# A change to a kernel

A Trainium2 kernel in Tile. Each change is traced through the code before it is run; then its result is given, and at the end why.

## The inputs

From the reference program:

~~~python
kernel_name = 'mk_conv_preact_d2_conv_nchw256_7c378b'
~~~

The reference program's inputs, by name, type and shape:

~~~text
x: float32 [2, 256, 64, 64]
L0_conv_gamma: float32 [256]
L0_conv_beta: float32 [256]
L0_conv_W_in: float32 [1024, 256]
L0_conv_conv_w: float32 [512, 1, 4]
L0_conv_conv_b: float32 [512]
L0_conv_W_xp: float32 [48, 512]
L0_conv_W_dt: float32 [512, 16]
L0_conv_b_dt: float32 [512]
L0_conv_A_log: float32 [512, 16]
L0_conv_D: float32 [512]
L0_conv_W_out: float32 [256, 512]
L0_conv_W1: float32 [1024, 256]
L0_conv_b1: float32 [1024]
L0_conv_W2: float32 [256, 1024]
L0_conv_b2: float32 [256]
L1_conv_qkv_w: float32 [768, 256]
L1_conv_qkv_b: float32 [768]
~~~

## The kernel

This version passes the check below. Parts that the changes do not touch are left out, as marked.

~~~python
import heapq
import itertools
import math
from contextlib import ExitStack
import concourse.bass as bass
import concourse.tile as tile
from concourse import mybir
from concourse._compat import with_exitstack
from concourse.masks import make_identity
F32 = mybir.dt.float32
F32R = mybir.dt.float32r
AF = mybir.ActivationFunctionType
ALU = mybir.AluOpType
AX = mybir.AxisListType
PSUM = bass.MemoryType.PSUM
DRAM = bass.MemoryType.DRAM
P = 128
T = 512
GROUP = 8
HEADS = 8
D = 32
# ... lines 22 to 28 stand in the diff
    out += [small.tile([P, 2], F32, name=f"gn_sc{k}") for k in range(KC)]
# ... lines 30 to 51 stand in the diff
        self.now = 0
        self.waiting = []
    def start(self, slot, gen):
        self.waiting.append([slot, gen])
    def run(self):
        for entry in list(self.waiting):
            if entry[0] <= self.now:
                try:
                    entry[0] = self.now + (next(entry[1]) or 1)
# ... lines 61 to 66 stand in the diff
        self.bufs, self.free = bufs, free
        self.asked = 0
        self.given = []
class Buf:
    def __init__(self, ring=None, parts=1, tile=None):
        self.ring, self.parts, self.tile = ring, parts, tile
        self.left, self.free, self.given = 0, 0.0, False
    def __getitem__(self, part):
        return (self, part)
class Plan:
    HANDOVER = {"PE": 0.22, "ACT": 0.12, "DVE": 0.12, "POOL": 0.12, "SP": 0.2}
    AGAIN = {"PE": 0.0, "ACT": 0.13, "DVE": 0.2, "POOL": 0.13, "SP": 0.0}
    TABLE = 1.4
    TABLES = {"exp": "natural_log_exp_and_others", "gelu": "gelu_and_others", "silu": "silu_and_others"}
    class Task:
        pass
    def __init__(self, nc):
        self.nc = nc
        self.tasks = []
        self.writer, self.readers = {}, {}
    @staticmethod
    def keys(items):
        for item in items:
            if isinstance(item, Buf):
                for part in range(item.parts):
                    yield item, part
            else:
                yield item
    def add(self, engine, due, cost, emit, reads=(), writes=(), tables=(), lands=0.0):
        if engine == "SP" and due < 32:
            cost = min(cost, 0.8)
        task = Plan.Task()
        task.engine, task.due, task.cost, task.emit = engine, due, cost, emit
        task.tables, task.lands, task.at = tables, lands, len(self.tasks)
        deps = set()
        reads, writes = list(self.keys(reads)), list(self.keys(writes))
        for key in reads:
            deps.add(self.writer.get(key))
        for key in writes:
            deps.add(self.writer.get(key))
            deps.update(self.readers.get(key, ()))
        for key in reads:
            self.readers.setdefault(key, []).append(task)
        for key in writes:
# ... lines 111 to 114 left out
        for dep in deps:
            dep.behind.append(task)
        task.bufs = list({id(b): b for b, _ in reads + writes}.values())
# ... lines 118 to 122 left out
        self.tasks.append(task)
    def room(self, task, now):
        taken = {}
        for buf in task.bufs:
# ... lines 127 to 129 left out
            n = taken[ring] = taken.get(ring, -1) + 1
# ... lines 131 to 137 left out
    def order(self):
        waiting = {}
        for task in self.tasks:
            waiting.setdefault(task.engine, [])
            if not task.deps:
                waiting[task.engine].append(task)
# ... lines 144 to 149 left out
        while len(out) < len(self.tasks):
# ... lines 151 to 153 left out
            for engine, tasks in waiting.items():
                if free[engine] > now:
# ... lines 156 to 159 left out
                for task in tasks:
                    if task.ready <= now and task.due <= dues[oldest].due + HORIZON:
                        rank = (task.due + (SWITCH if task.tables and table not in task.tables else 0), task.at)
# ... lines 163 to 168 left out
                out.append(task)
# ... lines 170 to 175 left out
                free[engine] = end
                done = end + task.lands
# ... lines 178 to 180 left out
                for buf in task.new:
                    buf.ring.given.append(buf)
                    buf.given = True
                for buf in task.bufs:
                    buf.left -= 1
                    buf.free = max(buf.free, done + self.HANDOVER[engine])
                    if not buf.left:
                        heapq.heappush(times, buf.free)
                for other in task.behind:
                    other.deps -= 1
                    handover = self.AGAIN if other.engine == engine else self.HANDOVER
                    other.ready = max(other.ready, done + handover[engine])
                    if not other.deps:
                        waiting[other.engine].append(other)
                        heapq.heappush(times, other.ready)
# ... lines 196 to 207 left out
def mamba_stage(ctx, tc, xs, stats_out, consts, w, outs, scratch):
    nc = tc.nc
    ident, gmat, lnmat, eps_t = consts
    IMAGES = len(xs)
    C, L = xs[0].shape
    KC = C // P
# ... lines 214 to 219 left out
    HID = w["W1T"].shape[1]
# ... lines 221 to 228 left out
    wp = ctx.enter_context(tc.tile_pool(name="l0w", bufs=1))
    sb = ctx.enter_context(tc.tile_pool(name="l0s", bufs=2))
    dr = ctx.enter_context(tc.tile_pool(name="l0d", bufs=2, space=DRAM))
    ps = ctx.enter_context(tc.tile_pool(name="l0ps", bufs=2, space=PSUM))
    def ring(name, bufs, n=1, pool=None, rows=P, dtype=F32, free=False):
        return Ring(pool or sb, [rows, T] if n == 1 else [rows, n, T], name, bufs, dtype, free)
    mm = ring("mm", 3, pool=ps, free=True)
# ... lines 236 to 242 left out
    r_da0, r_da1 = ring("da0", 3, pool=sc), ring("da1", 2, pool=ps)
    r_bn, r_dbu1 = ring("bn", 2, pool=ps), ring("dbu1", 2, 2, pool=sc)
    r_h, r_y = ring("h", 5, 2, pool=sc), ring("y", 1, pool=ps)
    r_proj, r_bc = ring("proj", 2), ring("bc", 1, rows=NP, pool=sc)
    r_hid, r_xb = ring("hid", 1, KH), ring("x_back", 1, KC)
    r_gn = Ring(sb, [P, 8], "gn", 2)
    plan = Plan(nc)
    add = plan.add
    def image_tile(x, t):
        return x.rearrange("(k p) l -> p k l", p=P)[:, :, bass.ts(t, T)]
    stats_in = [wp.tile([P, KC, NT, nc.vector.BN_STATS_DIM], F32, name=f"stats_in{b}") for b in range(IMAGES)]
    stats_bufs = [Buf(parts=KC * NT, tile=s) for s in stats_in + stats_out]
    def first(b, t, due):
        xt = Buf(r_h)
        load = lambda: nc.sync.dma_start(xt.tile, image_tile(xs[b], t))
        stats = lambda k: nc.vector.bn_stats(stats_in[b][:, k, t, :], xt.tile[:, k, :])
        if b == 0:
            xt.tile = r_h.make()
            load()
            for k in range(KC):
                stats(k)
            return
        add("SP", due + 8, 0.8, load, [], [xt], lands=3.0)
        for k in range(KC):
            add("DVE", due + 1.5, 0.7, lambda k=k: stats(k), [xt], [stats_bufs[b][k * NT + t]])
    with tc.manual_schedule():
# ... lines 269 to 272 left out
        r_yn.given.append(first_yn)
        nc.sync.dma_start(first_yn.tile, image_tile(xs[0], 0))
    def load_rows(name, src, k):
        t = wp.tile([P, k, src.shape[1]], F32, name=name)
        nc.sync.dma_start(t, src.rearrange("(k p) f -> p k f", p=P))
        return t
    def load_vec(name, src, k):
        t = wp.tile([P, k], F32, name=name)
# ... lines 281 to 284 left out
    conv_w = wp.tile([P, KD, TAPS], F32, name="conv_w")
# ... lines 286 to 290 left out
    neg_a = wp.tile([P, KD, QUAD, NQ], F32, name="neg_a")
# ... lines 292 to 296 left out
    d_vec = load_vec("d_vec", w["D"], KD)
    perm = r_yn.make()[:, 0, 0:P]
    nc.sync.dma_start(perm, w["perm"])
    sum4 = wp.tile([P, PQ], F32, name="sum4")
# ... lines 301 to 303 left out
    nc.scalar.activation(neg_a, neg_a, AF.Exp)
    nc.vector.tensor_scalar_mul(neg_a, neg_a, -1.0)
    diag_d = wp.tile([P, KD, P], F32, name="diag_d")
    for k in range(KD):
        nc.vector.tensor_scalar_mul(diag_d[:, k, :], perm, d_vec[:, k : k + 1])
    taps = wp.tile([P, KD, TAPS, P], F32, name="taps")
# ... lines 310 to 312 left out
    w_dt = wp.tile([NS, 2, DI], F32R, name="w_dt")
    nc.gpsimd.memset(w_dt.bitcast(F32), 0.0)
    pick = wp.tile([NS, NQ, P], F32R, name="pick")
# ... lines 316 to 320 left out
    projs = [wp.tile([NS, T], F32R, name=f"proj{i}") for i in range(2)]
# ... lines 322 to 324 left out
    w_out, w_1, w_2 = (
        wp.tile([P, k, C if name != "w_1" else HID], F32, name=name)
# ... lines 327 to 329 left out
    def load_late():
        nc.sync.dma_start(b_qkv, w["qkv_b"].rearrange("(k p) -> p k", p=P))
        for tile_, name in ((w_out, "W_outT"), (w_1, "W1T"), (w_2, "W2T")):
            nc.sync.dma_start(tile_, w[name].rearrange("(k p) f -> p k f", p=P))
    state = wp.tile([P, IMAGES, KD, QUAD, NQ], F32, name="state")
    nc.vector.memset(state, 0.0)
    halo = wp.tile([P, IMAGES, KD, HALO], F32, name="halo")
# ... lines 337 to 339 left out
    scales = wp.tile([P, IMAGES + 1, KC, 2], F32, name="scales")
    scales_buf = Buf(parts=(IMAGES + 1) * KC, tile=scales)
    stored = [Buf() for _ in range(IMAGES * NT)]
    b_qkv = wp.tile([P, 3 * KC], F32, name="b_qkv")
    def matmul(out, pairs):
        for i, (lhsT, rhs) in enumerate(pairs):
            nc.tensor.matmul(out, lhsT=lhsT, rhs=rhs, start=(i == 0), stop=(i == len(pairs) - 1))
    def group_norm(b, k, due):
        s = Buf(r_gn)
        p1, p2 = Buf(mm), Buf(mm)
# ... lines 350 to 358 left out
        def root():
            nc.scalar.activation(s.tile[:, 5:6], p2.tile[:, 0:1], AF.Ln, bias=eps_t)
            nc.scalar.activation(scales[:, b, k, 1:2], s.tile[:, 5:6], AF.Exp, scale=-0.5)
# ... lines 362 to 366 left out
        add("PE", due, 0.4, lambda: matmul(p1.tile[:, 0:1], [(gmat, s.tile[:, 0:1])]), [s], [p1])
        add("DVE", due + 1, 0.6, spread, [p1], [s])
        add("PE", due - 1.5, 0.4, lambda: matmul(p2.tile[:, 0:1], [(gmat, s.tile[:, 4:5])]), [s], [p2])
        add("ACT", due, 0.6, root, [p2], [s, out], ("exp",))
        add("DVE", due - 7.5, 0.2, shift, [s], [out])
    class Tile:
# ... lines 373 to 375 left out
    def front(i):
# ... lines 377 to 380 left out
        def norm(k):
            y = yn.tile[:, k, :]
            nc.scalar.activation(y, y, AF.Identity, bias=scales[:, b, k, 0:1], scale=scales[:, b, k, 1:2])
# ... lines 384 to 387 left out
        mean = Buf(mm)
        add("PE", due - 40, 1.72, lambda: matmul(mean.tile, [(lnmat, yn.tile[:, k, :]) for k in range(KC)]), [yn], [mean])
        sq = [Buf(r_tmp) for _ in range(KC)]
        var = Buf(mm)
# ... lines 392 to 397 left out
        def rstd():
            nc.scalar.activation(var.tile, var.tile, AF.Ln, bias=eps_t)
            nc.scalar.activation(var.tile, var.tile, AF.Exp, scale=-0.5)
        add("PE", due - 41.5, 1.72, lambda: matmul(var.tile, [(lnmat, s.tile) for s in sq]), sq, [var])
        add("ACT", due - 36.5, 1.19, rstd, [], [var], ("exp",))
        for k in range(KC):
            def scale(k=k):
                y = yn.tile[:, k, :]
                nc.vector.scalar_tensor_tensor(y, y, gamma[:, k : k + 1], var.tile, ALU.mult, ALU.mult)
            def shift(k=k):
                y = yn.tile[:, k, :]
                nc.scalar.activation(y, y, AF.Identity, bias=beta[:, k : k + 1])
            add("DVE", due - 45, 0.66, scale, [var], [yn[k]])
# ... lines 411 to 414 left out
        pp, bc = Buf(mm), Buf(r_bc)
# ... lines 416 to 419 left out
        def halves():
# ... lines 421 to 425 left out
        add("ACT", due - 3, 0.48, lambda: nc.scalar.copy(proj.tile[:NP, :], pp.tile[:NP, :]), [pp], [proj])
        add("ACT", due - 13.5, 0.48, lambda: nc.scalar.copy(bc.tile, pp.tile[:NP, :]), [pp], [bc])
        add("SP", due - 14, 0.4, store_bc, [bc], [d.bc], lands=1.6)
        add("DVE", due - 16, 0.72, halves, [pp, proj], [proj])
# ... lines 430 to 432 left out
    def conv(d, b, k, due):
        px, pc, xm = Buf(mm), Buf(mm), Buf(r_xm, 2)
        h = halo_buf[b * KD + k]
        def project():
            matmul(px.tile, [(w_in[:, c, bass.ts(k, P)], d.yn.tile[:, c, :]) for c in range(KC)])
        def convolve():
            matmul(pc.tile, [(taps[:, k, j, :], xm.tile[:, j : j + T]) for j in range(TAPS)])
        def silu():
            nc.scalar.activation(d.u[k].tile, pc.tile, AF.Silu, bias=conv_b[:, k : k + 1])
        add("PE", due - 10, 1.72, project, [d.yn], [px, xm])
        add("ACT", due - 5, 0.15, lambda: nc.scalar.copy(xm.tile[:, 0:HALO], halo[:, b, k, :]), [h], [xm[0]])
        add("ACT", due + 2, 0.49, lambda: nc.scalar.copy(xm.tile[:, HALO:], px.tile), [px], [xm[1]])
        add("ACT", due + 4, 0.25, lambda: nc.scalar.copy(halo[:, b, k, :], xm.tile[:, T:]), [xm], [h])
        add("PE", due + 4.5, 3.44, convolve, [xm], [pc, d.u[k]])
        add("ACT", due + 0.5, 0.59, silu, [pc], [d.u[k]], ("silu",))
    def softplus(d, k, due):
        pd, dt, lw, w1 = Buf(mm), Buf(r_dt), Buf(r_lw), Buf(r_tmp)
        bias = b_dt[:, k : k + 1]
        d.dt[k], d.dtu[k] = Buf(), Buf()
        def exps():
            nc.scalar.activation(dt.tile, pd.tile, AF.Relu, bias=bias)
            nc.scalar.activation(pd.tile, pd.tile, AF.Abs, bias=bias)
            nc.scalar.activation(pd.tile, pd.tile, AF.Exp, scale=-1.0)
        def logs():
            nc.scalar.activation(lw.tile, pd.tile, AF.Ln, bias=1.0)
            nc.scalar.activation(w1.tile, pd.tile, AF.Identity, bias=1.0)
# ... lines 459 to 463 left out
        add("PE", due - 3.5, 0.5, lambda: matmul(pd.tile, [(w_dt[:, i, bass.ts(k, P)], d.proj.tile) for i in range(2)]), [d.proj], [pd, dt, lw])
# ... lines 465 to 472 left out
    def gate(d, k, due):
        pz, z = Buf(mm), Buf(r_z)
        d.z.append(z)
        def project():
            matmul(pz.tile, [(w_in[:, c, bass.ds(DI + k * P, P)], d.yn.tile[:, c, :]) for c in range(KC)])
        add("PE", due + 7.5, 1.72, project, [d.yn], [pz, z])
        add("ACT", due + 9, 0.5, lambda: nc.scalar.activation(z.tile, pz.tile, AF.Silu), [pz], [z], ("silu",))
    def back(i):
# ... lines 481 to 484 left out
        for m in range(KC):
            po = Buf(mm)
            def project(k, po=po, m=m):
                if k == 0 and b == 0:
                    nc.tensor.matmul(po.tile, lhsT=ident, rhs=yn.tile[:, m, :], start=True, stop=False)
                nc.tensor.matmul(
                    po.tile,
                    lhsT=w_out[:, k, bass.ts(m, P)],
# ... lines 493 to 500 left out
            if b == 0:
                keep = lambda m=m, po=po: nc.scalar.copy(yn.tile[:, m, :], po.tile)
                add("ACT", due + 2 * m + 8.5, 0.49, keep, [po], [yn[m]])
# ... lines 504 to 509 left out
        for f in range(KH):
            ph = Buf(mm)
            def up(f=f, ph=ph):
                matmul(ph.tile, [(w_1[:, c, bass.ts(f, P)], yn.tile[:, c, :]) for c in range(KC)])
            def gelu(f=f, ph=ph):
                nc.scalar.activation(hid.tile[:, f, :], ph.tile, AF.Gelu, bias=b_1[:, f : f + 1])
            add("PE", due + 5 + 1.5 * f + 0.5, 1.72, up, [yn], [ph, hid if f == 0 else hid[f]])
            add("ACT", due + 6 + 1.5 * f - 6.5, 0.59, gelu, [ph], [hid[f]], ("gelu",))
        for m in range(KC):
            acc = Buf(mm)
            def down(f, acc=acc, m=m):
# ... lines 521 to 524 left out
                for f in (f, f + 1):
                    nc.tensor.matmul(
                        acc.tile, lhsT=w_2[:, f, bass.ts(m, P)], rhs=hid.tile[:, f, :], start=False, stop=(f == KH - 1)
# ... lines 528 to 532 left out
            def end(m=m, acc=acc):
                x = xt.tile[:, m, :]
                if b == 0:
                    nc.scalar.activation(x, acc.tile, AF.Identity, bias=b_2[:, m : m + 1])
                else:
                    nc.vector.scalar_tensor_tensor(x, acc.tile, b_2[:, m : m + 1], x, ALU.add, ALU.add)
            def stats(m=m):
# ... lines 540 to 544 left out
            add("DVE", due + 25 + 4 * m - 0.5, 0.61, stats, [xt[m]], [stats_bufs[IMAGES + b][m * NT + t]])
        store = lambda: nc.sync.dma_start(image_tile(outs[b], t), xt.tile)
        add("SP", due + 29.5, 1.7, store, [xt], [stored[b * NT + t]], lands=3.3)
    def qkv(b, t, due):
        hid = Buf(r_hid, KH)
        halves = [hid[5], hid[6]]
        def flat(a, n):
            return hid.tile[:, a : a + n, :].rearrange("p a t -> p (a t)")
        def weights(c, at, n):
            return flat(0, 3)[:, c * 3 * C + at : c * 3 * C + at + n]
        def load_weights(c):
            nc.sync.dma_start(weights(c, 0, 3 * C), w["qkv_wT"][c * P : (c + 1) * P, :])
        def load():
            nc.sync.dma_start(hid.tile[:, 3:5, :], image_tile(outs[b], t))
        def norm(k):
            x = hid.tile[:, 3 + k, :]
            sc = scales[:, IMAGES + b, k, :]
            nc.scalar.activation(x, x, AF.Identity, bias=sc[:, 0:1], scale=sc[:, 1:2])
# ... lines 563 to 568 left out
        for n, (i, m) in enumerate(((1, 0), (1, 1), (0, 0), (0, 1))):
            pm = Buf(mm)
            def project(i=i, m=m, pm=pm):
                matmul(pm.tile, [(weights(c, i * C + m * P, P), hid.tile[:, 3 + c, :]) for c in range(KC)])
            def high(i=i, m=m, pm=pm):
                bias = b_qkv[:, i * KC + m : i * KC + m + 1]
                nc.scalar.activation(hid.tile[:, 5, :].bitcast(F32R), pm.tile, AF.Identity, bias=bias)
            def low(i=i, m=m, pm=pm):
                bias = b_qkv[:, i * KC + m : i * KC + m + 1]
                nc.vector.scalar_tensor_tensor(
                    hid.tile[:, 6, :].bitcast(F32R), pm.tile, bias, hid.tile[:, 5, :], ALU.add, ALU.subtract
# ... lines 580 to 584 left out
            at = due + 3 + 2.2 * n
            add("PE", at - 3, 1.72, project, [hid[k] for k in range(5)], [pm, *halves])
            add("ACT", at - 6, 0.59, high, [pm], [hid[5]])
            add("DVE", at - 4.5, 0.66, low, [pm, hid[5]], [hid[6]])
            add("SP", at - 6, 1.7, store, halves, [], lands=3.3)
        for j in range(0, T // P, 2):
            pv = Buf(mm)
            def project(j=j, pv=pv):
                for n in range(2):
                    rows = bass.ts(j + n, P)
                    matmul(pv.tile[:, bass.ts(n, C)], [(hid.tile[:, 3 + c, rows], weights(c, 2 * C, C)) for c in range(KC)])
# ... lines 596 to 602 left out
            at = due + 4 + 2.2 * j
            add("PE", at + 0.5, 1.72, project, [hid[k] for k in range(5)], [pv, hid[7]])
            add("ACT", at - 5.5, 0.49, lambda pv=pv: nc.scalar.copy(hid.tile[:, 7, :], pv.tile), [pv], [hid[7]])
            add("SP", at - 9, 1.0, store, [hid[7]], [], lands=2.5)
    class Step:
# ... lines 608 to 613 left out
    def pooled(pair):
        return pair * 11 % 16 < 11
    def load_rep(g, src, rep, at, quarter):
        def load():
            rows = src.tile.rearrange("(c j) t -> c (j t)", j=QUAD)[:, quarter * T : (quarter + 2) * T]
            nc.sync.dma_start(rep.tile[:, at : at + 2, :], rows.unsqueeze(1).to_broadcast([PQ, QUAD, 2 * T]))
        add("SP", g - 5.5, 1.7, load, [src], [rep[at], rep[at + 1]], lands=3.3)
    def load_row(g, ring_, at):
        i, _, qd, _ = where(g)
        row = Buf(ring_)
        def load():
            src = tiles[i].bc.tile[at + qd * QUAD : at + (qd + 1) * QUAD, :]
# ... lines 626 to 628 left out
    def step(g):
# ... lines 630 to 641 left out
        if k == 0 and quarter == 0:
            d.b.append(load_row(g, r_b, 0))
            d.c.append(load_row(g, r_c, N))
# ... lines 645 to 652 left out
        def decay(j):
            scale = neg_a[:, k, quarter + j, qd : qd + 1]
            nc.scalar.activation(da[j].tile, dt.tile[:, j, :], AF.Exp, scale=scale)
# ... lines 656 to 667 left out
        def keep():
            nc.scalar.copy(state[:, b, k, quarter : quarter + 2, qd : qd + 1], h.tile[:, :, T - 1 : T])
# ... lines 670 to 681 left out
        add("ACT", g - 13, 0.1, keep, [h], [state_buf[at] for at in states])
# ... lines 683 to 688 left out
        pair = [steps.pop(g - 1), steps.pop(g)]
        def add_up():
            if qd == 0:
                nc.tensor.matmul(y.tile, lhsT=diag_d[:, k, :], rhs=d.u[k].tile, start=True, stop=False)
            for j in range(QUAD):
                nc.tensor.matmul(
                    y.tile[j * PQ : (j + 1) * PQ, :],
                    lhsT=sum4,
                    rhs=pair[j // 2].h.tile[:, j % 2, :],
# ... lines 698 to 700 left out
        add("PE", g - 2, 1.92 if qd == 0 else 1.06, add_up, [s.h for s in pair] + ([d.u[k]] if qd == 0 else []), [y])
        if qd == NQ - 1:
            add("DVE", g + 8, 0.58, lambda: nc.vector.tensor_mul(d.z[k].tile, y.tile, d.z[k].tile), [y], [d.z[k]])
# ... lines 704 to 711 left out
    for i, d in enumerate(tiles):
# ... lines 713 to 728 left out
class Scratch:
    def __init__(self, pool, groups, L):
        self.qk = pool.tile([groups, 2, L // T, 2, D, 4, T], F32, name="qk_dram")
        self.v = pool.tile([groups, P, L // P, P], F32, name="v_dram")
        self.x = pool.tile([groups, P, L], F32, name="x_dram")
    def image(self, b):
        return self.x[b * KG : (b + 1) * KG].rearrange("g c t -> (g c) t")
def load_stack(queue, dst, src, which):
    src = src.rearrange("s c h t -> s c (h t)")
    dst = dst.rearrange("p h t -> p (h t)").bitcast(F32)
    for i in range(2):
        if which:
            queue.dma_start(dst[2 * i * D : 2 * (i + 1) * D, :], src.rearrange("s c x -> (s c) x"))
        else:
            for j in range(2):
                queue.dma_start(dst[(2 * i + j) * D : (2 * i + j + 1) * D, :], src[i])
@with_exitstack
def attention(ctx, tc, stats, consts, w, outs, scratch, range_t):
    nc = tc.nc
    ident, gmat, _, eps_t = consts
    C, L = outs[0].shape
    KC = C // P
    NT = L // T
    NC = L // P
    SCALE = 1.0 / math.sqrt(D)
    p2 = ctx.enter_context(tc.tile_pool(name="l1p2", bufs=2))
    wp = ctx.enter_context(tc.tile_pool(name="l1w", bufs=1))
    ps_s = ctx.enter_context(tc.tile_pool(name="l1pss", bufs=1, space=PSUM))
    ps_o = ctx.enter_context(tc.tile_pool(name="l1pso", bufs=1, space=PSUM))
    b_qkv = wp.tile([P, 3 * KC], F32, name="b_qkv")
    nc.sync.dma_start(b_qkv, w["qkv_b"].rearrange("(k p) -> p k", p=P))
    ones = wp.tile([P, D], F32, name="ones")
    nc.gpsimd.memset(ones, 1.0)
    v = wp.tile([P, NC, C], F32, name="v")
    kp = ctx.enter_context(tc.tile_pool(name="l1k", bufs=NT))
    ep = ctx.enter_context(tc.tile_pool(name="l1e", bufs=3))
    ec = ctx.enter_context(tc.tile_pool(name="l1c", bufs=2))
    p1 = ctx.enter_context(tc.tile_pool(name="l1p1", bufs=1))
    p3 = ctx.enter_context(tc.tile_pool(name="l1p3", bufs=2))
    kq = ctx.enter_context(tc.tile_pool(name="l1kq", bufs=1))
    w_qkv = wp.tile([P, KC, 3 * C], F32, name="w_qkv")
# ... lines 770 to 785 stand in the diff
    xn = {}
    def load_x(t):
        if t >= NT:
            return
        if t < 2:
            if t == 0:
                xn["q"] = p2.tile([P, 4, T], F32R, name="q").bitcast(F32)
            xn[t] = xn["q"][:, KC * t : KC * t + KC, :]
        else:
            if t % 2 == 0:
                xn["e"] = ep.tile([P, 4, T], F32, name="e")
            at = KC * (t % 2)
            xn[t] = xn["e"][:, at : at + KC, :]
        nc.sync.dma_start(xn[t], scratch.image(1).rearrange("(k p) l -> p k l", p=P)[:, :, bass.ts(t, T)])
    def normalise(t):
        for c in range(KC):
            nc.vector.tensor_scalar(
# ... lines 803 to 839 stand in the diff
                project(t, 1)
                side.run()
            if t + 1 < NT:
                normalise(t + 1)
            project(t, 0)
            side.run()
            if t == NT - 1:
                image.ahead()
            project_values(t)
            side.run()
            load_x(t + 2)
            if t == 1:
                image.load_queries(0)
            if 0 < t <= FIRST:
                image.load_keys(0, t - 1)
        for t in range(FIRST, NT):
            image.load_keys(0, t)
    def image(b):
        x, out = scratch.image(b), outs[b]
        keys, queries = {}, {}
        def load_keys(g, t, queue=nc.sync):
            k = keys[g, t] = (kq if g and t == 0 else kp).tile([P, 4, T], F32R, name="k")
            load_stack(queue, k, scratch.qk[b * KG + g, 1, t], 1)
        def load_queries(i, queue=nc.sync):
            if i < KG * NT:
                g, t = divmod(i, NT)
                q = queries[i] = p2.tile([P, 4, T], F32R, name="q")
                load_stack(queue, q, scratch.qk[b * KG + g, 0, t], 0)
        def load_prepared():
            def load_values(g, t, queue=nc.sync):
                cs = bass.ts(t, T // P)
                queue.dma_start(v[:, cs, g * P : (g + 1) * P], scratch.v[b * KG + g, :, cs, :])
            load_queries(0, nc.scalar)
            load_keys(0, 0, nc.scalar)
            load_values(0, 0, nc.scalar)
            for t in range(1, NT):
                load_keys(0, t)
                load_values(0, t)
            for g in range(1, KG):
                for t in range(NT):
                    load_values(g, t)
        class Slot:
            pass
        S = KG * NT * NC
        K = S // 2
# ... lines 885 to 890 stand in the diff
            single, first, second, three = ORDERS[k % 2]
            low = min(three)
            places = [(0, 2, single)]
# ... lines 894 to 916 stand in the diff
                todo[s] = Slot()
                at = place(c)
                if c == 0 or at == 1 and c > 1:
                    todo[s].chunk = todo.pop("chunk", None) or chunk()
# ... lines 921 to 933 stand in the diff
            return c if c < 4 else 1 + (c - 4) % 3
        def sum_chunk(s, out):
            terms = todo[s].chunk.rearrange("p q h t k -> p (h t) q k")
            nc.vector.tensor_reduce(out, terms, AX.XY, ALU.add)
        def values(k):
            for s in (2 * k, 2 * k + 1):
                i, c = divmod(s, NC)
                g = i // NT
                if c == 0:
                    tiles[i].po = ps_o.tile([P, T], F32, name="po")
                for h in range(4):
                    nc.tensor.matmul(
                        tiles[i].po[h * D : (h + 1) * D, :],
                        lhsT=v[:, c, g * P + h * D : g * P + (h + 1) * D],
                        rhs=todo[s].e[h],
                        start=(c == 0),
                        stop=(c == NC - 1),
                    )
        def last(i):
            return b == 1 and i == KG * NT - 1
        def add_up(s):
            i, c = divmod(s, NC)
            tile_ = tiles[i]
            eb = todo[s].e2
            if last(i) and c >= NC - 2:
                return
            if c == 0:
                tile_.acc_p = p3.tile([P, 2, T], F32, name="acc_p")
                tile_.eb0 = eb
                return
            acc_p = tile_.acc_p
            if c == 1:
                nc.gpsimd.tensor_add(acc_p, tile_.eb0, eb)
            elif c in SHARED:
                if c == SHARED[0]:
                    tile_.acc_2 = p1.tile([P, T], F32, name="acc_2")
                    nc.vector.tensor_copy(tile_.acc_2, eb[:, 0, :])
                else:
                    nc.vector.tensor_add(tile_.acc_2, tile_.acc_2, eb[:, 0, :])
                nc.gpsimd.tensor_add(acc_p[:, 1, :], acc_p[:, 1, :], eb[:, 1, :])
            else:
                nc.gpsimd.tensor_add(acc_p, acc_p, eb)
        def finish(i):
            g, t = divmod(i, NT)
            d = tiles[i]
            cols = bass.ts(t, T)
            po = p1.tile([P, T], F32, name="po_sb")
            terms = [todo[i * NC + NC - 1].chunk[:, 0, :, :, k] for k in range(2)]
            acc = p1.tile([P, 2, T], F32, name="acc_sb")
            nc.vector.tensor_add(acc, terms[0], terms[1])
            nc.vector.tensor_copy(po, d.po)
            res = p3.tile([P, T], F32, name="res")
            nc.sync.dma_start(res, x[g * P : (g + 1) * P, cols])
# ... lines 987 to 998 stand in the diff
            r = sums
            for j in range(T // P):
                nc.vector.reciprocal(r[:, bass.ts(j, P)], sums[:, bass.ts(j, P)])
                yield 2
            nc.gpsimd.tensor_mul(po, po, r)
            yield 2
            bias = b_qkv[:, 2 * KC + g : 2 * KC + g + 1]
            nc.vector.scalar_tensor_tensor(res, po, bias, res, ALU.add, ALU.add)
            nc.sync.dma_start(out[g * P : (g + 1) * P, cols], res)
            nc.vector.tensor_reduce(range_t[:, 1, at : at + 1], r, AX.X, ALU.max)
        def end():
            i = KG * NT - 1
            g, t = divmod(i, NT)
# ... lines 1012 to 1018 stand in the diff
            terms += [[d.acc_p[:, 0, :], d.acc_2, before.e[2], slot.e[2]]]
            terms += [[d.acc_p[:, 1, :], before.e[3], slot.e[3]]]
            def sum_up(rounds):
# ... lines 1022 to 1046 stand in the diff
            while k <= K or b == 1 and side.waiting:
                side.phase = k
                for s in (2 * k, 2 * k + 1) if k < K else ():
                    i, c = divmod(s, NC)
                    if c == 0:
                        if k > 0 or b == 0:
                            tiles[i] = Slot()
                        load_queries(i + 1)
                    if i % NT == NT - 1 and i < KG * NT - 1 and c % (T // P) == 0:
                        load_keys(i // NT + 1, c * P // T)
                    if b == 1 and 1 <= i <= KG:
                        nc.sync.dma_start(scratch.v[b * KG + i - 1, :, c, :], v[:, c, (i - 1) * P : i * P])
                    if b == 0 and s == S - 24:
                        load_x(0)
                        load_x(1)
                    if b == 0 and s == S - 14:
                        normalise(0)
                if k < K and (k > 0 or b == 0):
                    exponentials(k)
                if b == 0 and k == K:
                    project(0, 1)
                if 0 < k <= K:
                    ending = end() if b == 1 and k == K else iter(())
                    next(ending, None)
                    values(k - 1)
                    next(ending, None)
                    if k % (NC // 2) == 0 and not last(k // (NC // 2) - 1):
                        side.start(side.now, finish(k // (NC // 2) - 1))
                for _ in range(2):
                    side.run()
                phase_logits(k + 1)
                k += 1
        def ahead():
            tiles[0] = Slot()
            phase_logits(0)
            exponentials(0)
        this = Slot()
        this.load_queries, this.load_keys = load_queries, load_keys
        this.ahead, this.phase_logits, this.run = ahead, phase_logits, run
        if b == 0:
            this.load = load_prepared
        return this
    with tc.manual_schedule():
        nc.scalar.preload_act_table_set(Plan.TABLES["exp"])
# ... lines 1091 to 1097 stand in the diff
        images[1].run()
@with_exitstack
def out_of_range(ctx, tc, range_t):
    nc = tc.nc
    pool = ctx.enter_context(tc.tile_pool(name="range", bufs=1))
    ps = ctx.enter_context(tc.tile_pool(name="range_ps", bufs=1, space=PSUM))
    all_rows = pool.tile([P, 1], F32, name="all_rows")
    nc.vector.memset(all_rows, 1.0)
    top = pool.tile([P, 2], F32, name="range_top")
    nc.vector.tensor_reduce(top, range_t, AX.X, ALU.max)
    bad = pool.tile([P, 2], F32, name="range_bad")
    nc.vector.tensor_scalar(bad, top, 1e25, None, ALU.is_gt)
    count = ps.tile([1, 2], F32, name="range_count")
    nc.tensor.matmul(count, lhsT=all_rows, rhs=bad, start=True, stop=True)
    flag = pool.tile([1, 1], F32, name="range_flag")
    nc.vector.tensor_reduce(flag, count, AX.X, ALU.max)
    nc.vector.tensor_scalar_min(flag, flag, 1.0)
    flag_i = pool.tile([1, 1], mybir.dt.int32, name="range_flag_i")
    nc.vector.tensor_copy(flag_i, flag)
    return nc.values_load(flag_i[0:1, 0:1], min_val=0, max_val=1)
@with_exitstack
def attention_any_range(ctx, tc, consts, w, out, scratch):
    nc = tc.nc
    ident = consts[0]
    groups, _, L = scratch.x.shape
    B, C, _ = out.shape
    NT = L // T
    NC = L // P
    SCALE = 1.0 / math.sqrt(D)
    out = out.rearrange("b (g c) t -> (b g) c t", c=P)
    p1 = ctx.enter_context(tc.tile_pool(name="g1", bufs=1))
    p2 = ctx.enter_context(tc.tile_pool(name="g2", bufs=2))
    ps = ctx.enter_context(tc.tile_pool(name="gps", bufs=2, space=PSUM))
    bv = p1.tile([P, B, KG], F32, name="g_bv")
    for b in range(B):
        nc.sync.dma_start(bv[:, b, :], w["qkv_b"][2 * C : 3 * C].rearrange("(g c) -> c g", c=P))
    ones = p1.tile([P, D], F32, name="g_ones")
    nc.vector.memset(ones, 1.0)
    with tc.For_i(0, groups, 1) as g:
        k = p1.tile([P, NT, 4, T], F32R, name="g_k")
        for t in range(NT):
            load_stack(nc.sync, k[:, t], scratch.qk[bass.ds(g, 1), 1, t].rearrange("o s c h t -> (o s) c h t"), 1)
        v = p1.tile([P, NC, P], F32, name="g_v")
        nc.sync.dma_start(v, scratch.v[bass.ds(g, 1)].rearrange("o p s c -> (o p) s c"))
        bias = p1.tile([P, 1], F32, name="g_bias")
        nc.vector.tensor_copy(bias, bv.rearrange("p b g -> p (b g)")[:, bass.ds(g, 1)])
        with tc.For_i(0, NT, 1) as t:
            q = p1.tile([P, 4, T], F32R, name="g_q")
            load_stack(nc.sync, q, scratch.qk[bass.ds(g, 1), 0, bass.ds(t, 1)].rearrange("o n s c h t -> (o n s) c h t"), 0)
            o = p1.tile([P, T], F32, name="g_o")
            x = p1.tile([P, T], F32, name="g_x")
            nc.sync.dma_start(x, scratch.x[bass.ds(g, 1), :, bass.ds(t * T, T)].rearrange("o c t -> (o c) t"))
            for h in range(4):
                def logits(c):
                    s = ps.tile([P, T], F32, name="g_s")
# ... lines 1153 to 1158 left out
                high = ps.tile([P, T], F32, name="g_high")
                for i in range(T // P):
                    tr = ps.tile([P, P], F32, name="g_tr")
                    nc.tensor.transpose(tr, top[:, bass.ts(i, P)], ident)
                    col = p2.tile([P, 1], F32, name="g_col")
                    nc.vector.tensor_reduce(col, tr, AX.X, ALU.max)
                    wide = p2.tile([P, P], F32, name="g_wide")
                    nc.vector.tensor_copy(wide, col.to_broadcast([P, P]))
                    nc.tensor.matmul(high[:, bass.ts(i, P)], lhsT=wide, rhs=ident, start=True, stop=True)
                nc.vector.tensor_copy(top, high)
                po = ps.tile([2 * D, T], F32, name="g_po", bufs=1)
                for c in range(NC):
                    e = p2.tile([P, T], F32, name="g_e")
                    nc.vector.tensor_sub(e, logits(c), top)
                    nc.scalar.activation(e, e, AF.Exp, scale=SCALE)
                    for i, lhsT in enumerate((v[:, c, h * D : (h + 1) * D], ones)):
                        nc.tensor.matmul(
                            po[i * D : (i + 1) * D, :], lhsT=lhsT, rhs=e, start=(c == 0), stop=(c == NC - 1)
                        )
                r = p2.tile([D, T], F32, name="g_r")
                nc.vector.reciprocal(r, po[D : 2 * D, :])
                nc.vector.tensor_mul(o[h * D : (h + 1) * D, :], po[0:D, :], r)
            nc.vector.scalar_tensor_tensor(o, o, bias, x, ALU.add, ALU.add)
            nc.sync.dma_start(out[bass.ds(g, 1), :, bass.ds(t * T, T)].rearrange("o c t -> (o c) t"), o)
@with_exitstack
def conv_preact_kernel(ctx: ExitStack, tc: tile.TileContext, x: bass.AP, w: dict, out: bass.AP):
    nc = tc.nc
    B, C, L = x.shape
    KC = C // P
    NT = L // T
    const = ctx.enter_context(tc.tile_pool(name="const", bufs=1))
    ident = const.tile([P, P], F32, name="ident")
    make_identity(nc, ident)
    gmat = const.tile([P, P], F32, name="gmat")
    nc.sync.dma_start(gmat, w["group_mean"])
    lnmat = const.tile([P, P], F32, name="lnmat")
    nc.vector.memset(lnmat, 1.0 / C)
    eps_t = const.tile([P, 1], F32, name="eps_t")
    nc.vector.memset(eps_t, EPS)
    consts = (ident, gmat, lnmat, eps_t)
# ... lines 1199 to 1206 left out
def kernel(**inputs):
# ... lines 1208 to 1210 left out
    given = {n: np.asarray(a) for n, a in inputs.items()}
    B, C, H, W = given["x"].shape
    arrays = {"x": given["x"].reshape(B, C, H * W)}
    for name in ("gamma", "beta", "conv_w", "conv_b", "b_dt", "D", "b1", "b2"):
# ... lines 1215 to 1219 left out
    qkv = np.arange(3 * C).reshape(3 * KG, 4, D)
    qkv[: 2 * KG] = qkv[: 2 * KG].transpose(0, 2, 1).reshape(2 * KG, 4, D)
    for name in ("qkv_wT", "qkv_b"):
        arrays[name] = arrays[name][..., qkv.reshape(-1)]
    arrays["group_mean"] = np.kron(np.eye(P // GROUP), np.ones((GROUP, GROUP))).astype(np.float32) / GROUP
# ... lines 1225 to 1227 left out
    arrays["sum4"] = np.kron(np.eye(P // QUAD), np.ones((QUAD, 1))).astype(np.float32)
# ... lines 1229 to 1237 left out
    arrays = {n: np.ascontiguousarray(a) for n, a in arrays.items()}
    nc = bacc.Bacc("TRN2", target_bir_lowering=False, num_devices=1)
    aps = {
        n: nc.dram_tensor(f"in_{n}", a.shape, mybir.dt.from_np(a.dtype), kind="ExternalInput").ap()
        for n, a in arrays.items()
    }
    out = nc.dram_tensor("out", (B, C, H * W), F32, kind="ExternalOutput").ap()
    with tile.TileContext(nc) as tc:
        conv_preact_kernel(tc, aps.pop("x"), aps, out)
    r = run_bass_kernel_spmd(nc, [{f"in_{n}": a for n, a in arrays.items()}], core_ids=[0])
    return r.results[0]["out"].reshape(B, C, H, W)
~~~

## The check

Each version is built for the chip and then run in the instruction-level simulator with its race detector on. The run must end, and the outputs must be finite and agree with the reference within bounds. A version can fail by a data race, a semaphore race, a deadlock, NaN or inf, wrong values, a read of memory that it has not written, or a refusal by the build. The simulator fills memory that was never written with NaN and refuses most reads of bytes that still belong to an earlier tile. Tile gives a tile its slot at its first write; tiles of one tag take their slots in the order in which the code first writes them, while other ready work may be reordered; a deadlock over slots is found when the kernel is built.

## Change 1, to the kernel above

~~~diff
--- before.py
+++ after.py
@@ -22,7 +22,7 @@
 QUAD = 4
 KG = HEADS * D // P
 EPS = 1e-5
-def group_norm_scales(nc, small, psum_tile, stats, gmat, eps_t, out):
+def group_norm_scales(nc, small, psum, stats, gmat, eps_t, out):
     KC = stats.shape[1]
     mv = [small.tile([P, 2], F32, name=f"gn_mv{k}") for k in range(KC)]
     e = [small.tile([P, 2], F32, name=f"gn_e{k}") for k in range(KC)]
@@ -30,22 +30,24 @@
     for k in range(KC):
         nc.vector.bn_aggr(mv[k], stats[:, k, :, :].rearrange("p a s -> p (a s)"))
     yield 4
-    ps = psum_tile()
+    ps, log, bank = psum()
     for k in range(KC):
-        nc.tensor.matmul(ps[:, k : k + 1], lhsT=gmat, rhs=mv[k][:, 0:1], start=True, stop=True)
+        mm = nc.tensor.matmul(ps[:, k : k + 1], lhsT=gmat, rhs=mv[k][:, 0:1], start=True, stop=True)
+        log.note(mm, "pe", [bank], True)
     for k in range(KC):
-        nc.scalar.copy(out[k][:, 0:1], ps[:, k : k + 1])
+        log.note(nc.scalar.copy(out[k][:, 0:1], ps[:, k : k + 1]), "act", [bank], False)
     yield 2
     for k in range(KC):
         nc.vector.tensor_sub(e[k][:, 0:1], mv[k][:, 0:1], out[k][:, 0:1])
         nc.vector.tensor_mul(e[k][:, 1:2], e[k][:, 0:1], e[k][:, 0:1])
         nc.vector.tensor_add(e[k][:, 1:2], e[k][:, 1:2], mv[k][:, 1:2])
     yield 4
-    ps = psum_tile()
+    ps, log, bank = psum()
     for k in range(KC):
-        nc.tensor.matmul(ps[:, k : k + 1], lhsT=gmat, rhs=e[k][:, 1:2], start=True, stop=True)
+        mm = nc.tensor.matmul(ps[:, k : k + 1], lhsT=gmat, rhs=e[k][:, 1:2], start=True, stop=True)
+        log.note(mm, "pe", [bank], True)
     for k in range(KC):
-        nc.scalar.activation(e[k][:, 0:1], ps[:, k : k + 1], AF.Ln, bias=eps_t)
+        log.note(nc.scalar.activation(e[k][:, 0:1], ps[:, k : k + 1], AF.Ln, bias=eps_t), "act", [bank], False)
         nc.scalar.activation(out[k][:, 1:2], e[k][:, 0:1], AF.Exp, scale=-0.5)
 class Slots:
     def __init__(self):
@@ -61,6 +63,31 @@
                 except StopIteration:
                     self.waiting.remove(entry)
         self.now += 1
+class Banks:
+    def __init__(self, tc, tile_, name):
+        self.tc, self.tile, self.name = tc, tile_, name
+        self.written, self.read = {}, {}
+    def note(self, made, engine, banks, writes):
+        ins = made.ins
+        need = []
+        for b in banks:
+            last = self.written.get(b)
+            if last and last[0] != engine:
+                need.append(last[1])
+            if writes:
+                need += [r for e, r in self.read.get(b, {}).items() if e != engine]
+        for other in ("pe", "act", "dve"):
+            if other != engine:
+                self.tc.declare_no_dep(ins, group=self.name + other, keep=need, reason="other banks")
+        for n in need:
+            info = mybir.DependencyInfo(mybir.DependencyClass.Sync, mybir.DependencyReason.DATA)
+            self.tc.add_manual_dep(ins, n.name, info, reason="same bank")
+        self.tc.add_to_no_dep_group(self.name + engine, ins)
+        for b in banks:
+            if writes:
+                self.written[b], self.read[b] = (engine, ins), {}
+            else:
+                self.read.setdefault(b, {})[engine] = ins
 class Ring:
     def __init__(self, pool, shape, name, bufs, dtype=F32, free=False):
         self.make = lambda: pool.tile(shape, dtype, name=name, tag=name, bufs=bufs)
@@ -770,16 +797,14 @@
     gn = []
     side = Slots()
     banks = ps_s.tile([P, 7, T], F32, name="s")
+    log = Banks(tc, banks, "s_")
     pairs = itertools.cycle((0, 2, 4))
-    def s_pair():
-        k = next(pairs)
-        return banks[:, k : k + 2, :]
     ORDERS = (
         (0, (5, 6), (3, 4), (1, 2, 0)),
         (3, (5, 6), (0, 1), (2, 4, 3)),
     )
     def spare():
-        return banks[:, 1 if side.phase % 2 else 4, :]
+        return 1 if side.phase % 2 else 4
     def chunk():
         return ec.tile([P, 2, 2, T, 2], F32, name="chunk")
     FIRST = 3
@@ -803,37 +828,43 @@
                 xn[t][:, c, :], xn[t][:, c, :], gn[c][:, 0:1], gn[c][:, 1:2], ALU.subtract, ALU.mult
             )
     def project(t, i):
-        pm = s_pair()
+        bank = next(pairs)
+        pm = banks[:, bank : bank + 2, :]
         for m in range(KC):
             for c in range(KC):
-                nc.tensor.matmul(
+                mm = nc.tensor.matmul(
                     pm[:, m, :],
                     lhsT=w_qkv[:, c, bass.ds(i * C + m * P, P)],
                     rhs=xn[t][:, c, :],
                     start=(c == 0),
                     stop=(c == KC - 1),
                 )
+                log.note(mm, "pe", [bank + m], True)
         halves = chunk().rearrange("p q h t k -> p q (h t k)").rearrange("p q (m t) -> p q m t", t=T)
         for m in range(KC):
             bias = b_qkv[:, i * KC + m : i * KC + m + 1]
-            nc.scalar.activation(halves[:, 0, m, :].bitcast(F32R), pm[:, m, :], AF.Identity, bias=bias)
-            nc.vector.scalar_tensor_tensor(
+            high = nc.scalar.activation(halves[:, 0, m, :].bitcast(F32R), pm[:, m, :], AF.Identity, bias=bias)
+            log.note(high, "act", [bank + m], False)
+            low = nc.vector.scalar_tensor_tensor(
                 halves[:, 1, m, :].bitcast(F32R), pm[:, m, :], bias, halves[:, 0, m, :], ALU.add, ALU.subtract
             )
+            log.note(low, "dve", [bank + m], False)
             nc.sync.dma_start(scratch.qk[KG + m, i, t].rearrange("s c h t -> (c h) s t"), halves[:, :, m, :])
     def project_values(t):
-        pm = s_pair()
-        flat = pm.rearrange("p a t -> p (a t)")
+        bank = next(pairs)
+        flat = banks[:, bank : bank + 2, :].rearrange("p a t -> p (a t)")
         for j in range(T // P):
             for c in range(KC):
-                nc.tensor.matmul(
+                mm = nc.tensor.matmul(
                     flat[:, bass.ts(j, C)],
                     lhsT=xn[t][:, c, bass.ts(j, P)],
                     rhs=w_qkv[:, c, 2 * C : 3 * C],
                     start=(c == 0),
                     stop=(c == KC - 1),
                 )
-        nc.scalar.copy(v[:, bass.ts(t, T // P), :].rearrange("p s c -> p (s c)"), flat)
+                log.note(mm, "pe", [bank + j * C // T], True)
+        copy = nc.scalar.copy(v[:, bass.ts(t, T // P), :].rearrange("p s c -> p (s c)"), flat)
+        log.note(copy, "act", [bank, bank + 1], False)
     def prepare(image):
         for t in range(NT):
             if t > 0:
@@ -885,6 +916,7 @@
         SHARED = [c for c in range(8, NC) if c % 8 in (0, 2, 4, 5, 6)]
         todo = {}
         tiles = {}
+        phases = {}
         def phase_logits(k):
             if k >= K:
                 return
@@ -894,23 +926,28 @@
             places += [(0, h, first[h]) for h in range(2)]
             places += [(1, h, second[h]) for h in range(2)]
             places += [((0, 3), (1, 2), (1, 3))[bank - low] + (bank,) for bank in three]
-            for late, h, bank in places:
+            for n, (late, h, bank) in enumerate(places):
+                if n == 7:
+                    e = phases[k] = ep.tile([P, 4, T], F32, name="e")
+                    exponential(e[:, 0, :], single, 1)
                 i, c = divmod(2 * k + late, NC)
                 kt, kj = divmod(c * P, T)
-                nc.tensor.matmul(
+                mm = nc.tensor.matmul(
                     banks[:, bank, :],
                     lhsT=keys[i // NT, kt][:, h, kj : kj + P],
                     rhs=queries[i][:, h, :],
                     start=True,
                     stop=True,
                 )
-        def exponential(e, ps):
-            nc.scalar.activation(e, ps, AF.Exp, scale=SCALE)
+                log.note(mm, "pe", [bank], True)
+        def exponential(e, bank, n):
+            ps = banks[:, bank, :] if n == 1 else banks[:, bank : bank + n, :]
+            done = nc.scalar.activation(e, ps, AF.Exp, scale=SCALE)
+            log.note(done, "act", range(bank, bank + n), False)
         def exponentials(k):
             single, first, second, three = ORDERS[k % 2]
             low = min(three)
-            e = ep.tile([P, 4, T], F32, name="e")
-            exponential(e[:, 0, :], banks[:, single, :])
+            e = phases.pop(k)
             for late, pair in enumerate((first, second)):
                 s = 2 * k + late
                 c = s % NC
@@ -921,13 +958,13 @@
                 else:
                     todo[s].chunk = todo[s - 1].chunk
                 terms = todo[s].chunk[:, at // 2, :, :, at % 2]
-                exponential(terms, banks[:, pair[0] : pair[0] + 2, :])
+                exponential(terms, pair[0], 2)
                 todo[s].e2 = e[:, 2 * late : 2 * late + 2, :]
                 todo[s].e = [terms[:, 0, :], terms[:, 1, :], e[:, 2 * late, :], e[:, 2 * late + 1, :]]
                 if at == 3 and not (last(s // NC) and c == NC - 2):
                     todo["chunk"] = chunk()
                     sum_chunk(s, todo["chunk"].rearrange("p q h t k -> p q (h t) k")[:, 0, :, 0])
-            exponential(e[:, 1:4, :], banks[:, low : low + 3, :])
+            exponential(e[:, 1:4, :], low, 3)
             for s in (2 * k, 2 * k + 1):
                 add_up(s)
         def place(c):
@@ -987,12 +1024,15 @@
             yield 2
             nc.vector.tensor_add(d.acc_p[:, 0, :], d.acc_p[:, 0, :], d.acc_2)
             yield 2
-            ps = spare()
+            bank = spare()
             for h in range(4):
                 part = acc[:, h, :] if h < 2 else d.acc_p[:, h - 2, :]
-                nc.tensor.matmul(ps[h * D : (h + 1) * D, :], lhsT=ones, rhs=part, start=True, stop=True)
+                mm = nc.tensor.matmul(
+                    banks[h * D : (h + 1) * D, bank, :], lhsT=ones, rhs=part, start=True, stop=True
+                )
+                log.note(mm, "pe", [bank], True)
             sums = p1.tile([P, T], F32, name="sums")
-            nc.scalar.copy(sums, ps)
+            log.note(nc.scalar.copy(sums, banks[:, bank, :]), "act", [bank], False)
             yield 2
             at = b * KG * NT + i
             nc.vector.tensor_reduce(range_t[:, 0, at : at + 1], sums, AX.X, ALU.max)
@@ -1012,7 +1052,8 @@
             d = tiles[i]
             res = p3.tile([P, T], F32, name="res")
             nc.sync.dma_start(res, x[g * P : (g + 1) * P, bass.ts(t, T)])
-            ps = spare()
+            bank = spare()
+            ps = banks[:, bank, :]
             nc.scalar.activation(res, res, AF.Identity, bias=b_qkv[:, 2 * KC + g : 2 * KC + g + 1])
             before, slot = todo[S - 2], todo[S - 1]
             terms = [[before.chunk[:, k // 2, h, :, k % 2] for k in range(4)] + [slot.e[h]] for h in range(2)]
@@ -1022,25 +1063,26 @@
                 for n in rounds:
                     for h in range(4):
                         if n < len(terms[h]):
-                            nc.tensor.matmul(
+                            mm = nc.tensor.matmul(
                                 ps[h * D : (h + 1) * D, :],
                                 lhsT=ones,
                                 rhs=terms[h][n],
                                 start=(n == 0),
                                 stop=(n + 1 == len(terms[h])),
                             )
+                            log.note(mm, "pe", [bank], True)
             sum_up(range(1))
             yield
             sum_up(range(1, 5))
             r = p1.tile([P, T], F32, name="sums")
             for j in range(T // P):
-                nc.vector.reciprocal(r[:, bass.ts(j, P)], ps[:, bass.ts(j, P)])
+                log.note(nc.vector.reciprocal(r[:, bass.ts(j, P)], ps[:, bass.ts(j, P)]), "dve", [bank], False)
             po = p1.tile([P, T], F32, name="po_sb")
             nc.vector.tensor_mul(po, d.po, r)
             nc.gpsimd.tensor_add(res, po, res)
             nc.sync.dma_start(out[g * P : (g + 1) * P, bass.ts(t, T)], res)
             at = b * KG * NT + i
-            nc.vector.tensor_reduce(range_t[:, 0, at : at + 1], ps, AX.X, ALU.max)
+            log.note(nc.vector.tensor_reduce(range_t[:, 0, at : at + 1], ps, AX.X, ALU.max), "dve", [bank], False)
             nc.vector.tensor_reduce(range_t[:, 1, at : at + 1], r, AX.X, ALU.max)
         def run():
             k = 0
@@ -1091,7 +1133,7 @@
         images = [image(b) for b in range(2)]
         images[0].load()
         nc.sync.dma_start(w_qkv, w["qkv_wT"].rearrange("(k p) f -> p k f", p=P))
-        side.start(0, group_norm_scales(nc, wp, spare, stats[1], gmat, eps_t, gn))
+        side.start(0, group_norm_scales(nc, wp, lambda: (banks[:, spare(), :], log, spare()), stats[1], gmat, eps_t, gn))
         images[0].phase_logits(0)
         images[0].run()
         prepare(images[1])
~~~

### Trace

1. The diff, hunk by hunk.
- `group_norm_scales`: takes `ps, log, bank` and notes its matmuls and ACT reads on the spare bank.
- `Banks`: new. It keeps the last writer and last readers per bank, calls `declare_no_dep` against the other engines' groups, and adds manual Sync edges.
- Setup: `log` is made, `s_pair` goes, and `spare()` returns an index.
- `project`, `project_values`: banks come from `next(pairs)`, and every access is noted.
- `phases`: new dict. `phase_logits` makes tag `e` and emits the single-bank exponential before place 7.
- `exponential` takes a bank and a count; `exponentials` pops `phases`.
- `finish`, `end`: notes on the spare bank.
- `side.start`: passes a lambda.

2. Names and indices. `exponential` is defined after `phase_logits` but in the same closure, before any call. `phases[k]` is set in `phase_logits(k)` and popped in `exponentials(k)`. Image 0 calls `phase_logits(0)`, then `run` calls `exponentials(0)`. Image 1 does both in `ahead`, and `run` skips k = 0 by `if k < K and (k > 0 or b == 0)`. At the end `phase_logits(K)` returns at once, so no key is missing. `range(bank, bank + n)` can be walked twice. This closes.

3. Is bank 0 overwritten too soon? For even k, `ORDERS[0]` is single 0, first (5,6), second (3,4), three (1,2,0). Places 0 to 7 go to banks 0,5,6,3,4,1,2,0. At n == 7 the exponential of bank 0 is emitted; its need is matmul 0. Matmul 7 writes bank 0, and its need is `self.read[0]["act"]`, that exponential. For odd k the banks are 3,5,6,0,1,2,4,3, and bank 3 behaves the same way. The old text emitted the single exponential after all eight matmuls; the new placement gives each logit its own read, so this place is sounder than before.

4. Slots of `e`, three of them. `phase_logits(k+1)` writes e(k+1) at the end of trip k and needs the slot of e(k-2). Its readers are `values(k-2)`, emitted in trip k-1, and `add_up` of phase k-2, emitted in trip k-2. Both stand earlier in the code. At the image change, `load_x(2)`, `load_x(4)` and `load_x(6)` take one tile each, and image 1's phase 0 takes another in `ahead`. Earlier readers are emitted before each, so no cycle is seen.

5. Does `note` cover the bank hazards? A read needs the last write if another engine made it. A write needs the last read of each other engine. Keeping only the last one suffices: the Trainium skill on PSUM says ACT and DVE queues are strict FIFO and matmuls complete in program order. After the first matmul clears `read`, later matmuls of that bank follow it on PE. `project_values` notes `bank + j * C // T`: with C = 256, j = 0..3 gives +0,+0,+1,+1, matching the 256-column slices. `finish` writes and reads its bank without a yield between. `end` takes one bank, phase K even, thus 4, and both its parts are emitted before `side.run`. Bank coverage holds for write against read.

6. Read against read. The Trainium skill's PSUM page lists an ACT read with a DVE read of one bank and quadrant as a collision. `note` adds nothing between two reads. Where do ACT and DVE read one bank with no write between? Only in `project`: `high` reads `pm[:, m, :]` on ACT and `low` reads the same bank on DVE. What orders them must be the SBUF operand: `low` takes `halves[:, 0, m, :]`, which `high` writes.

7. Does that SBUF edge survive? Trip t = 0, i = 1, m = 0, with bank B. The four matmuls are noted. `high` is created and noted, and `add_to_no_dep_group("s_act", high)` enters it in the group. Then `low` is created with its edges: on the matmul through PSUM, and on `high` through `halves` and through the shared bank. Its note computes `last = ("pe", mm)`, so `need = [mm]`; `writes` is False, so readers are not added. Then it runs `declare_no_dep(ins, group="s_act", keep=[mm])`.

The call names an instruction, a group of instructions and the exceptions; it names no tile, and `self.tile` is stored but never passed. As printed it declares that `low` does not depend on any member of `s_act`, and `high` is a member outside `keep`. The manual edges restore only `mm`. So the RAW edge through `halves` goes, and nothing else on DVE waits for this `high`.

8. Consequence. DVE can start `low` once the matmul is done, at the same moment as `high`. It then reads `halves[:, 0, m, :]` while ACT writes it, and both read bank B together. The detector has two unordered accesses in either memory. If instead the builder limits the declaration to the overlap on `banks`, the edge stays and the place is sound; the printed call carries nothing that would so limit it.

9. The same question at other places. `end`: matmuls read `slot.e`, written by noted exponentials. The first matmul on bank 4 needs the last ACT read of bank 4; phase K-1 is odd, its three is (2,4,3), and that is the last exponential of all, so the data is ordered anyway. `finish`: `acc` and `acc_p` come from unnoted DVE and Pool work, so those edges remain. `group_norm_scales`: `mv` and `e` come from unnoted DVE work. `values` matmuls are unnoted and keep their edges to the exponentials. In `project` the `xn` operands come from unnoted DVE work or DMA. Only the pair `high`/`low` clearly rests on a group edge. Reuse of `chunk` slots between `low` and a later noted ACT write passes through releases whose handling is not printed.

10. Weighing. Bank order, slots, names and indices close. The open fault is the ACT to DVE edge through `halves`, exempted by `declare_no_dep` because `keep` holds only the same-bank writer. It occurs first in image 0's closing `project(0, 1)`. The forecast is a data race there, with the doubt that the declaration might concern the bank tile alone.

Verdict before the run: it fails with a data race (chance of passing: 42 in 100).

### Result

The version failed with a data race.

~~~text
PsumBankConflict: PSUM bank conflict (core 0): DVE READ(s_13835) and the earlier Activation READ(s_13835) both use PSUM bank 0, partitions 0-31, and nothing orders them: the earlier instruction is Activation instruction #3626 and engine DVE is only synchronized with Activation instructions through #3624.
Prior Instruction I-20836 : ACT Activation wait:S[PE_49]>=7370 out=[dt.float32r@chunk_20835_set:[[4096, 128], [1, 512]]] in=[dt.float32@s_13835_set:[[3584, 128], [1, 512]], dt.float32@b_qkv_13811_set+2:[[6, 128], [1, 1]], 1, 0] func=ActivationFunctionType.Identity  update:S[Activation_49]++1
Current Instruction I-20837 : DVE TensorScalarPtr wait:S[PE_49]>=7370 out=[dt.float32r@chunk_20835_set+2048:[[4096, 128], [1, 512]]] in=[dt.float32@s_13835_set:[[3584, 128], [1, 512]], dt.float32@b_qkv_13811_set+2:[[6, 128], [1, 1]], dt.float32@chunk_20835_set:[[4096, 128], [1, 512]]] op0=AluOpType.add reverse0=False op1=AluOpType.subtract reverse1=False apply_transpose=False is_tensor_scalar_addr=False is_scalar_tensor_tensor=True is_tensor_tensor_scan=False negate_second_output=False  update:S[DVE_49]++1
~~~

## Trying a fix

Steps 6 to 8 found this. Prior I-20836 (ACT) is `high`, current I-20837 (DVE) is `low`; both wait only for PE_49 >= 7370 and read bank 0, chunk_20835_set linking them. DVE knows Activation through #3624, not #3626. `note` must keep readers of other engines for reads too; this covers every noted bank.

~~~diff
--- before.py
+++ after.py
@@ -75,6 +75,5 @@
             if last and last[0] != engine:
                 need.append(last[1])
-            if writes:
-                need += [r for e, r in self.read.get(b, {}).items() if e != engine]
+            need += [r for e, r in self.read.get(b, {}).items() if e != engine]
         for other in ("pe", "act", "dve"):
             if other != engine:
~~~

For `low`, `need` now holds the matmul and `high`, so `keep` and the manual Sync edge order both the bank reads and the operand in `halves`. Every added edge points to an instruction already emitted, so it makes no cycle by itself. The later matmul still finds both readers in `self.read`. The remaining risk is another SBUF edge, such as a reused `chunk` slot, dropped by the group declaration; the DMA that reads `halves` should order that reuse. Chance of passing: 80 in 100.

The patched version passed the check.

The run confirms that one more member of `need` for reads is enough for this check; it was not run on a chip. The patch cures the fault. The printed code shows no other place where ACT and DVE both read a noted bank between two writes, so the added edge falls on `high` and `low`, which the operand in `halves` must order anyway. No part of the change and no legal overlap is given up.

## Why change 1 failed

Two reads of one PSUM bank, in the same 32-partition quadrant, by different engines need an order as much as a read against a write; the Trainium skill's PSUM page gives that rule. Before the change, the automatic edges of `low` on `high`, through `halves` and through the shared bank, supplied it.

A chip would be harmed. The same page says a ScalarE read together with a VectorE read on one bank × quadrant raises `PSUM_COLLISION` and mostly returns wrong data. `low` could also read `halves` unfinished.

The trace in hindsight. The forecast before the first run was right, and steps 6 to 8 decided it. The result settles step 8's doubt: the edge through `chunk` was lost, since the DVE instruction waits on PE alone.

Step 10's "occurs first in image 0's closing `project(0, 1)`" fits the message: the offset `+2` on `b_qkv` is `i * KC + m` with `i = 1` and `m = 0`, and bank 0 is the first of `(0, 2, 4)`. Every `project(t, 1)` draws bank 0 for `m = 0`, so the message alone does not fix `t`.

Step 5's "Keeping only the last one suffices" is said of writes against reads, and step 6 takes up reads against reads.

Step 9's remark on `chunk` slot releases rested on unprinted handling. The check raised nothing there in the patched version.

To carry over. When a change exempts instructions from automatic dependencies by group and puts back hand-kept edges, check every pair of accesses by different engines to one PSUM bank and quadrant, two reads included, and any SBUF bytes that members of different groups share, whether one reads what the other wrote or one overwrites what the other used.
